# A change to a kernel

A Trainium2 kernel in Tile. Each change is traced through the code before it is run; then its result is given, and at the end why.

## The inputs

From the reference program:

~~~python
kernel_name = 'mk_gps_d1_gnn_r8_0d03de'
~~~

The reference program's inputs, by name, type and shape:

~~~text
x: float32 [6250, 256]
src: int32 [100000]
dst: int32 [100000]
L0_gnn_W1: float32 [256, 256]
L0_gnn_b1: float32 [256]
L0_gnn_W2: float32 [256, 256]
L0_gnn_b2: float32 [256]
L0_mix_kln_weight: float32 [8, 1, 32]
L0_mix_kln_bias: float32 [8, 1, 32]
L0_mix_vln_weight: float32 [8, 1, 32]
L0_mix_vln_bias: float32 [8, 1, 32]
L0_ffn_gate_w: float32 [256, 8]
L0_ffn_gate_b: float32 [8]
L0_ffn_w1: float32 [8, 256, 1024]
L0_ffn_b1: float32 [8, 1024]
L0_ffn_w2: float32 [8, 1024, 256]
L0_ffn_b2: float32 [8, 256]
~~~

## The kernel

This version passes the check below. Parts that the changes do not touch are left out, as marked.

~~~python
from contextlib import ExitStack
import concourse.bass as bass
import concourse.tile as tile
from concourse import mybir
from concourse._compat import with_exitstack
F32 = mybir.dt.float32
BF16 = mybir.dt.bfloat16
F32R = mybir.dt.float32r
I32 = mybir.dt.int32
AF = mybir.ActivationFunctionType
OP = mybir.AluOpType
AX = mybir.AxisListType
ET = mybir.EngineType
P = 128
N = 6250
D = 256
NT = 49
LAST = N - (NT - 1) * P
G = 7
NG = NT // G
DZ = 2 * D
DW = DZ + 2
E_N = 100000
KTOP = 1 << 30
SR, SG = 98, 8
SW = SG * P
REM = E_N - (SR - 1) * SW
PSRC = 54 * P
PAD = 224.0
NB = NT
J0 = 24
JP = J0 // 2
NC = JP + 1
GT = 9
GE = GT * P
NW = NB * NC
BW = 256
NK = (NW + P) // P
NKB = -(-NK * P // NC)
SRT = (SR + 2) * SW
NSC = (E_N + P - 1) // P
AW = D + 2
RW = 2 * D + 2
NOV = (NT + 1) * P
H, HC = 8, 32
NE, F = 8, 1024
FC = F // P
CAP = 977
SLOTS = NE * CAP
CT = (CAP + P - 1) // P
CLAST = CAP - (CT - 1) * P
EPS = 1e-5
NZ = 16
MIX = 0.6
NR = 3
FMAX = 3.4028234663852886e38
def rows(t):
    return P if t < NT - 1 else LAST
@with_exitstack
def gnn_mix_moe_kernel(ctx: ExitStack, tc: tile.TileContext, x, src, dst, w1t, b1g, w2t, b2g,
                       kw, kb, vw, vb, gate_w, gate_b, fw1, fb1, fw2, fb2, out):
    nc = tc.nc
    dram = ctx.enter_context(tc.tile_pool(name="dram", bufs=1, space=bass.MemoryType.DRAM))
    z_d = dram.tile([NT * P, DZ], F32, name="z_d")
    srt_d = dram.tile([SRT], I32, name="srt_d")
    half_d = dram.tile([SR * SW // BW, BW], F32, name="half_d")
    low_d = dram.tile([NKB * NC], I32, name="low_d")
    st_d = dram.tile([64 * NC, 1], I32, name="st_d")
    ovf_d = dram.tile([NOV, AW], F32, name="ovf_d")
    buf_d = dram.tile([SLOTS + NT * P, RW], F32, name="buf_d")
    const = ctx.enter_context(tc.tile_pool(name="const", bufs=1))
    jp = const.tile([P, P], I32, name="jp")
    nc.gpsimd.iota(jp, pattern=[[1, P]], base=0, channel_multiplier=-1)
    ident = const.tile([P, P], F32, name="ident")
    nc.vector.tensor_scalar(ident, jp, 0.0, None, op0=OP.is_equal)
    before = const.tile([P, P], BF16, name="before")
    nc.vector.tensor_scalar(before, jp, 0.0, None, op0=OP.is_gt)
    minus = const.tile([P, P], F32R, name="minus")
    nc.vector.tensor_scalar(minus, ident, -1.0, None, op0=OP.mult)
    ones_b = const.tile([P, P], BF16, name="ones_b")
    nc.vector.memset(ones_b, 1.0)
    ones_f = const.tile([P, P], F32, name="ones_f")
    nc.vector.memset(ones_f, 1.0)
    iot = const.tile([P, 2 * P], I32, name="iot")
    nc.gpsimd.iota(iot, pattern=[[1, 2 * P]], base=0, channel_multiplier=0)
    lane = const.tile([P, P], F32, name="lane")
    nc.vector.tensor_copy(lane, iot[:, :P])
    rev = const.tile([P, NE], F32, name="rev")
    nc.vector.tensor_scalar(rev, iot[:, :NE], -1.0, float(NE), op0=OP.mult, op1=OP.add)
    tok_i = const.tile([P, NT], I32, name="tok_i")
    nc.gpsimd.iota(tok_i, pattern=[[P, NT]], base=SLOTS, channel_multiplier=1)
    tok = const.tile([P, NT], F32, name="tok")
    nc.vector.tensor_copy(tok, tok_i)
    num = const.tile([P, NT], F32, name="num")
    nc.vector.tensor_scalar(num, tok, -float(SLOTS), None, op0=OP.add)
    eps = const.tile([P, 1], F32, name="eps")
    nc.vector.memset(eps, EPS)
    mv1 = const.tile([P, NT, 2], F32, name="mv1")
    rs1 = const.tile([P, NT], F32, name="rs1")
    nm1 = const.tile([P, NT], F32, name="nm1")
    st_r = const.tile([1, NW + 1], I32, name="st_r")
    nscan = const.tile([1, 1], I32, name="nscan")
    gw = const.tile([P, 2, NE], F32, name="gw")
    gb = const.tile([P, NE], F32, name="gb")
    fb1_s = const.tile([P, NE * FC], F32, name="fb1_s")
    wc = const.tile([P, 2, D], F32, name="wc")
    bias = const.tile([P, D], F32, name="bias")
    kwc = const.tile([P, 2], F32, name="kwc")
    kbc = const.tile([P, 2], F32, name="kbc")
    vwr = const.tile([P, D], F32, name="vwr")
    vbr = const.tile([P, D], F32, name="vbr")
    zs_ = ExitStack()
    z_p = zs_.enter_context(tc.tile_pool(name="z", bufs=1))
    z_s = z_p.tile([P, J0, DW], F32R, name="z_s")
    def load_x(t, t0, n):
        full = n if t0 + n < NT else n - 1
        if full < n:
            nc.vector.memset(t[:, n - 1, :], 0.0)
        if full:
            nc.sync.dma_start(t[:, :full, :],
                              x[t0 * P:(t0 + full) * P, :].rearrange("(t p) d -> p t d", p=P))
        if full < n:
            nc.sync.dma_start(t[:LAST, n - 1, :], x[(NT - 1) * P:, :])
    with tc.tile_pool(name="early", bufs=1) as ep, tc.tile_pool(name="work", bufs=2) as wp, \
            tc.tile_pool(name="eps", bufs=1, space=bass.MemoryType.PSUM) as pp:
        s_i = ep.tile([SR, SW], I32, name="s_i")
        d_i = ep.tile([SR, SW], I32, name="d_i")
# ... lines 128 to 132 left out
        w2s = ep.tile([P, 2, D], F32, name="w2s")
# ... lines 134 to 136 left out
        bias2 = ep.tile([P, D], F32, name="bias2")
# ... lines 138 to 145 left out
        nc.scalar.dma_start(fb1_s, fb1)
        zero = ep.tile([P, RW], F32, name="zero")
        nc.gpsimd.memset(zero, 0.0)
        nc.gpsimd.memset(zero[:, RW - 1:], float(NT * P))
        nz = SLOTS // P
        nc.scalar.dma_start(buf_d[:nz * P, :].rearrange("(t p) d -> p t d", p=P),
                            zero[:, None, :].to_broadcast([P, nz, RW]))
        nc.scalar.dma_start(buf_d[nz * P:SLOTS, :], zero[:SLOTS - nz * P, :])
        nc.scalar.dma_start(ovf_d.rearrange("(t p) d -> p t d", p=P),
                            zero[:, None, :AW].to_broadcast([P, NT + 1, AW]))
        padk = ep.tile([2, SW], F32, name="padk")
# ... lines 157 to 159 left out
        kx = ep.tile([SR, SW], F32, name="kx")
        ky = ep.tile([SR, SW], F32, name="ky")
# ... lines 162 to 167 left out
        less_mean = ep.tile([P, P], F32, name="less_mean")
# ... lines 169 to 172 left out
        vu = ep.tile([P, G * 2, P + 1], F32, name="vu")
        nc.gpsimd.memset(vu[:, :, P:], 1.0)
        vh = vu[:, :, :P].rearrange("p k (h e) -> p k h e", e=HC)
        pS = pp.tile([P, 2, P + 2], F32, name="pS")
        xs, us = [], []
        def finish(g, u):
            nc.scalar.activation(vu[:, :, :P], u, AF.Square)
            hs = [P, G * 2, P // HC]
            sd = wp.tile(hs, F32, name="sd")
# ... lines 182 to 190 left out
        def mixer():
            for g in range(NG):
                gs = slice(g * G, (g + 1) * G)
                for n in range(len(xs), min(g + 3, NG)):
                    xs.append(wp.tile([P, G, D], F32, name="xg", bufs=3))
                    load_x(xs[n], n * G, G)
                xg = xs[g]
                st6 = wp.tile([P, G, 6], F32, name="st6")
# ... lines 199 to 206 left out
                u = ep.tile([P, G * 2, P], F32, name="u", bufs=2)
                for t in range(G):
# ... lines 209 to 212 left out
                    zr = z_s[:, tt, :] if tt < J0 else wp.tile([P, DW], F32R, name="zr", bufs=3)
                    xn = wp.tile([P, D], F32, name="xn")
                    nc.scalar.activation(xn, xg[:, t, :], AF.Identity, scale=rs1[:, tt:tt + 1],
                                         bias=nm1[:, tt:tt + 1])
                    pT = pp.tile([P, 2, P], F32, name="pT")
                    for c in range(2):
                        nc.tensor.transpose(pT[:, c, :], xn[:, c * P:(c + 1) * P], ident)
                    xT = wp.tile([P, 2, P], F32, name="xT")
                    nc.scalar.copy(xT, pT)
                    pz = pp.tile([P, D], F32, name="pz", bufs=2)
# ... lines 223 to 228 left out
                    pu = pp.tile([P, 2, P], F32, name="pz", bufs=2)
# ... lines 230 to 238 left out
        def tick():
            nonlocal due
            due += MIX
            while due >= 1:
                due -= 1
                next(pieces, None)
        cur, oth = kx, ky
        HS = SW // 2
        halves = (slice(0, HS), slice(HS, SW))
        def pairs(a, b, j, mirror=False):
            a = a.rearrange("r (m q) -> r m q", q=2 * j)
            b = b.rearrange("r (m q) -> r m q", q=2 * j)
            lo, hi = a[:, :, :j], a[:, :, j:]
            if mirror:
                hi = hi[:, :, ::-1]
            nc.vector.tensor_tensor(b[:, :, :j], lo, hi, op=OP.min)
            nc.vector.tensor_tensor(b[:, :, j:], lo, hi, op=OP.max)
        def step(j, mirror=False):
            nonlocal cur, oth
            pairs(cur, oth, j, mirror)
            cur, oth = oth, cur
            tick()
        def last_steps():
            nonlocal cur, oth
            for hf in halves:
                a, b = cur, oth
                for j in (4, 2, 1):
                    pairs(a[:, hf], b[:, hf], j)
                    a, b = b, a
                tick()
            cur, oth = oth, cur
# ... lines 270 to 274 left out
        def class_starts():
# ... lines 276 to 279 left out
            heads = wp.tile([SR, SR, SW // BW], F32, name="heads", bufs=1)
# ... lines 281 to 283 left out
            pf = pp.tile([P, SG, P], F32, name="pn")
            pf = pf.rearrange("p g r -> p (g r)")[:, :nq]
            nc.tensor.matmul(pf, ones_f[:SR, :], heads.rearrange("r a g -> r (a g)"), start=True, stop=True)
            below = wp.tile([P, NK, nq], BF16, name="below", bufs=1)
            nc.vector.tensor_tensor(below, pf[:, None, :].to_broadcast([P, NK, nq]),
                                    lowk[:, :, None].to_broadcast([P, NK, nq]), op=OP.is_lt)
            blk = wp.tile([P, 2, NK], F32, name="blk", bufs=1)
# ... lines 291 to 293 left out
            bi = wp.tile([P, 2, NK], I32, name="bi", bufs=1)
            nc.vector.tensor_copy(bi[:, 0, :], blk[:, 0, :])
            nc.vector.tensor_scalar(bi[:, 1, :], blk[:, 1, :], float(na), None, op0=OP.add)
            at = wp.tile([P, 2, NK], F32, name="at", bufs=1)
            for h in range(2):
                kb = wp.tile([P, NK, BW], F32, name="kb", bufs=1)
# ... lines 300 to 306 left out
            st_i = wp.tile([P, NK], I32, name="st_i", bufs=1)
# ... lines 308 to 311 left out
            size = wp.tile([1, NB, NC], F32, name="size", bufs=1)
            nc.vector.tensor_tensor(size.rearrange("o b c -> o (b c)"), st_r[:, 1:], st_r[:, :NW], op=OP.subtract)
            nc.vector.tensor_scalar(size[:, :, NC - 1:], size[:, :, NC - 1:], float(P - GE), None, op0=OP.add)
            most = wp.tile([1, 1], F32, name="most", bufs=1)
            nc.vector.tensor_reduce(most, size.rearrange("o b c -> o (b c)"), AX.X, OP.max)
            nc.vector.tensor_scalar(nscan, most, float(P), float(NSC), op0=OP.is_gt, op1=OP.mult)
        low_i = ep.tile([NKB, NC], I32, name="low_i")
        nc.gpsimd.iota(low_i, pattern=[[1, NC]], base=0, channel_multiplier=32)
        nc.vector.tensor_scalar(low_i, low_i, 15, KTOP, op0=OP.logical_shift_left, op1=OP.bitwise_or)
        nc.sync.dma_start(low_d.rearrange("(b c) -> b c", c=NC), low_i)
        lowk = ep.tile([P, NK], F32, name="lowk")
        nc.sync.dma_start(lowk.bitcast(I32), low_d[:NK * P].rearrange("(p k) -> p k", k=NK))
        for q in range(1, 8):
            B = 1 << q
            h = B // 2
            pn = pp.tile([P, SG, P], F32, name="pn")
            pr = pp.tile([P, SG, P], F32, name="pr")
# ... lines 329 to 334 left out
            c, o = (ep.tile([P, SG, SR], F32, name=f"c{i}") for i in range(2))
            low = wp.tile([P, SG, 64], F32, name="low", bufs=1)
# ... lines 337 to 379 left out
            pt = pp.tile([P, SG, P], F32, name="pn")
            lo = wp.tile([SR, SG, P // 2], F32, name="lo", bufs=1)
# ... lines 382 to 400 left out
        for _ in pieces:
            pass
        nc.vector.tensor_add(bias, bias, bias2)
        for c in range(2):
            cs = slice(c * P, (c + 1) * P)
            kwc1, kbc1 = kwc[:, c:c + 1], kbc[:, c:c + 1]
            su = ep.tile([P, P], F32, name="su")
            nc.vector.tensor_scalar(su, ones_f, pS[:, c, P:P + 1], None, op0=OP.mult)
            psr = pp.tile([P, P], F32, name="pz", bufs=2)
            nc.tensor.matmul(psr, su, ident, start=True, stop=True)
            a = ep.tile([P, P], F32, name=f"a{c}")
# ... lines 412 to 414 left out
            k1 = ep.tile([P, 2], F32, name=f"k1{c}")
# ... lines 416 to 424 left out
        for r0, r1 in ((0, 96), (96, SR)):
            nc.sync.dma_start(srt_d[r0 * SW:r1 * SW].rearrange("(r w) -> r w", w=SW), cur.bitcast(I32)[r0:r1])
    def add_rows(ps, lhsT, z, first, last):
        nc.tensor.matmul(ps[:, :AW], lhsT, z[:, D:], start=first, stop=False, skip_group_check=True)
        nc.tensor.matmul(ps[:, :D], lhsT, z[:, :D], start=False, stop=last, skip_group_check=True)
    nit = nc.values_load(nscan[0:1, 0:1], min_val=0, max_val=NSC,
                         skip_runtime_bounds_check_because="zero or NSC by its arithmetic")
    with tc.tile_pool(name="over", bufs=1) as op, \
            tc.tile_pool(name="ops", bufs=1, space=bass.MemoryType.PSUM) as pp:
        own = op.tile([P, 1], I32, name="own")
        nc.gpsimd.iota(own, pattern=[[0, 1]], base=NT * P, channel_multiplier=1)
        ownf = op.tile([P, 1], F32, name="ownf")
        nc.vector.tensor_copy(ownf, own)
        rank = op.tile([P, 1], F32, name="rank")
        nc.vector.tensor_scalar(rank, ownf, -float(NT * P), None, op0=OP.add)
        with tc.For_i(0, nit) as i:
            key = op.tile([P, 1], I32, name="key")
            nc.sync.dma_start(key, srt_d[bass.ds(i * P, P)].rearrange("(p o) -> p o", o=1))
            ngb = op.tile([P, 1], I32, name="ngb")
            nc.vector.tensor_scalar(ngb, key, 7, (1 << 13) - 1, op0=OP.logical_shift_right, op1=OP.bitwise_and)
            bk = op.tile([P, 1], I32, name="bk")
            nc.vector.tensor_scalar(bk, key, 20, 63, op0=OP.logical_shift_right, op1=OP.bitwise_and)
            sr = op.tile([P, 1], I32, name="sr")
            nc.vector.tensor_scalar(sr, key, P - 1, None, op0=OP.bitwise_and)
            nc.vector.scalar_tensor_tensor(sr, bk, float(P), sr, op0=OP.mult, op1=OP.add)
            cl = op.tile([P, 1], I32, name="cl")
            nc.vector.tensor_scalar(cl, ngb, 8, None, op0=OP.logical_shift_right)
            cf = op.tile([P, 1], F32, name="cf")
            nc.vector.tensor_scalar(cf, cl, float(NC - 1), None, op0=OP.min)
            room = op.tile([P, 1], F32, name="room")
# ... lines 455 to 457 left out
            first = op.tile([P, 1], I32, name="first")
# ... lines 459 to 461 left out
            on = op.tile([P, 1], F32, name="on")
            nc.vector.tensor_tensor(on, room, rank, op=OP.is_le)
            real = op.tile([P, 1], F32, name="real")
            nc.vector.tensor_scalar(real, sr, float(NT * P), None, op0=OP.is_lt)
            nc.vector.tensor_mul(on, on, real)
            tf = op.tile([P, 1], F32, name="tf")
# ... lines 468 to 470 left out
            ti = op.tile([P, 1], I32, name="ti")
            nc.vector.tensor_copy(ti, tf)
            wide = op.tile([P, P], F32, name="wide")
            nc.vector.tensor_scalar(wide, ones_f, tf, None, op0=OP.mult)
            pw = pp.tile([P, P], F32, name="pw")
            nc.tensor.transpose(pw, wide, ident)
            eqo = op.tile([P, P], F32R, name="eqo")
            nc.vector.tensor_scalar(eqo, pw, tf, None, op0=OP.is_equal)
            zo = op.tile([P, DW], F32R, name="zo")
# ... lines 480 to 482 left out
            po = pp.tile([P, AW], F32, name="po")
            add_rows(po, eqo, zo, True, True)
            so = op.tile([P, AW], F32, name="so")
# ... lines 486 to 491 left out
    def expert_weights(e):
        wp = wgt[e % 2]
        w1e = wp.tile([P, 2, F], F32, name="w1e")
        nc.scalar.dma_start(w1e, fw1[e].rearrange("(c p) f -> p c f", p=P))
        w2e = wp.tile([P, FC, D], F32, name="w2e")
        nc.scalar.dma_start(w2e, fw2[e].rearrange("(c p) d -> p c d", p=P))
        b2e = wp.tile([P, D], F32, name="b2e")
        nc.scalar.dma_start(b2e, fb2[e:e + 1, :].to_broadcast([P, D]))
        return w1e, w2e, b2e
    with tc.tile_pool(name="gather", bufs=1) as ap_, tc.tile_pool(name="gwork", bufs=2) as wp, \
            tc.tile_pool(name="gps", bufs=1, space=bass.MemoryType.PSUM) as pp:
        tl_ = ExitStack()
        lane_p = pp.tile([P, 2 * P], F32, name="lane_p")
        nc.vector.tensor_copy(lane_p, iot)
        base = ap_.tile([P, NW], I32, name="base")
        nc.gpsimd.iota(base, pattern=[[32, NB], [1, NC]], base=0, channel_multiplier=0)
        nc.vector.tensor_scalar(base, base, 15, KTOP, op0=OP.logical_shift_left, op1=OP.bitwise_or)
# ... lines 509 to 511 left out
        def windows(b):
            n = batch_of[b]
            i = b - batches[n][0]
            if not i:
                keys[n] = (ap_.tile([P, G, GT], I32, name="kg", bufs=2),
                           ap_.tile([G * NC, P], I32, name="kc", bufs=2))
# ... lines 518 to 524 left out
        def decode(n_):
            b0, nb = batches[n_]
            kg, kc = keys.pop(n_)
            idx = ap_.tile([P, G, GT], I32, name="idx", bufs=2)
            nc.vector.tensor_scalar(idx[:, :nb], kg[:, :nb], 7, (1 << 13) - 1, op0=OP.logical_shift_right,
                                    op1=OP.bitwise_and)
            pk = pp.tile([P, G * NC], F32, name="pc", bufs=2)
            n = nb * NC
            nc.tensor.transpose(pk[:, :n], kc.bitcast(F32)[:n], ident[:n, :n])
            ci = ap_.tile([P, G * NC], I32, name="ci", bufs=2)
            nvl = ap_.tile([P, G * NC], F32, name="nvl", bufs=2)
            sll = ap_.tile([P, G * NC], F32, name="sll", bufs=2)
# ... lines 537 to 542 left out
            sn = ap_.tile([P, G, GT], I32, name="sn", bufs=2)
# ... lines 544 to 547 left out
            lf = ap_.tile([P, G, GT], F32, name="lf", bufs=2)
# ... lines 549 to 555 left out
        for i in range(NZ):
            zt = ap_.tile([P, DW], F32R, name=f"zb{i}")
            nc.gpsimd.memset(zt.bitcast(F32)[:, DZ:], 1.0)
            zb.append(zt)
        def one_hots(b):
            idx, lf, nvl, sll = dec.pop(b)
            on = wp.tile([P, JP, 2 * P], BF16, name="on")
            nc.vector.tensor_tensor(on, lane_p[:, None, :].to_broadcast([P, JP, 2 * P]),
                                    nvl.to_broadcast([P, JP, 2 * P]), op=OP.is_equal)
            od = wp.tile([P, JP, P], BF16, name="od")
            nc.vector.tensor_tensor(od, lane_p[:, None, :P].to_broadcast([P, JP, P]),
                                    sll.to_broadcast([P, JP, P]), op=OP.is_equal)
            og = wp.tile([P, GT, P], F32R, name="og")
            nc.vector.tensor_tensor(og, lane_p[:, None, :P].to_broadcast([P, GT, P]),
                                    lf.to_broadcast([P, GT, P]), op=OP.is_equal)
            return idx, on, od, og
        listed, used = [], [0]
        def gathers():
            while listed and listed[0][0] < used[0] + NZ:
                n, i = listed.pop(0)
                nc.gpsimd.indirect_dma_start(
                    out=zb[n % NZ].bitcast(F32)[:, :DZ], out_offset=None, in_=z_d,
                    in_offset=bass.IndirectOffsetOnAxis(ap=i, axis=0))
        def counts(on, od, j0):
            n = min(4, J0 - j0)
            pc = pp.tile([P, 4, P], F32, name="pc", bufs=2)
            for j in range(j0, j0 + n):
                nc.tensor.matmul(pc[:, j - j0, :], on[:, j // 2, (j % 2) * P:(j % 2 + 1) * P],
                                 od[:, j // 2, :], start=True, stop=True, skip_group_check=True)
            cn = wp.tile([P, 4, P], F32R, name="cn", bufs=3)
            nc.scalar.copy(cn[:, :n, :], pc[:, :n, :])
            return cn
        def transposed(x_, name):
            pT = lp.tile([P, 2, P], F32, name="pT")
            for c in range(2):
                nc.tensor.transpose(pT[:, c, :], x_[:, c * P:(c + 1) * P], ident)
            xT = wp.tile([P, 2, P], F32, name=name)
            nc.scalar.copy(xT, pT)
            return xT
        wgt = [ctx.enter_context(tc.tile_pool(name="wgt0", bufs=1, side="right"))]
        ahead = [expert_weights(0)]
        ebase = ap_.tile([P, NT + 1, NE], F32, name="ebase")
        nc.vector.memset(ebase[:, 0, :], 0.0)
        lp = tl_.enter_context(tc.tile_pool(name="lps", bufs=1, space=bass.MemoryType.PSUM))
# ... lines 600 to 602 left out
        def inputs(b):
            k = group_of[b]
            if b == groups[k][0]:
                tokens[k] = (wp.tile([P, G, RW], F32, name="row", bufs=NR),
                             wp.tile([P, G, 6], F32, name="st6"), wp.tile([P, G, 2], F32, name="mv"))
            t = b - groups[k][0]
            load_x(tokens[k][0][:, t:t + 1, D:2 * D], b, 1)
            ovs[b] = wp.tile([P, AW], F32, name="ov", bufs=3)
            nc.sync.dma_start(ovs[b], ovf_d[b * P:(b + 1) * P, :])
        def place(b):
            k = group_of[b]
            return tokens[k], b - groups[k][0]
        def normed(b):
            (row, _, _), t = place(b)
            xn = wp.tile([P, D], F32, name="xn")
            nc.scalar.activation(xn, row[:, t, D:2 * D], AF.Identity, scale=rs1[:, b:b + 1],
                                 bias=nm1[:, b:b + 1])
            xTs[b] = transposed(xn, "xT")
        def projected(b):
            (row, _, _), t = place(b)
            xt = row[:, t, D:2 * D]
            py = lp.tile([P, D], F32, name="py")
            xT = xTs.pop(b)
            for c in range(2):
                nc.tensor.matmul(py, xT[:, c, :], wc[:, c, :], start=(c == 0), stop=(c == 1))
            nc.vector.tensor_add(xt, xt, bias)
            nc.vector.tensor_add(xt, xt, py)
        def meaned(b, pa):
            (row, st6, mv), t = place(b)
            xt = row[:, t, D:2 * D]
            ov = ovs.pop(b)
            nc.vector.tensor_add(ov, ov, pa)
            rc = wp.tile([P, 1], F32, name="rc", bufs=4)
            nc.vector.tensor_scalar(rc, ov[:, D:D + 1], 1.0, None, op0=OP.max)
            nc.vector.reciprocal(rc, rc)
            nc.vector.scalar_tensor_tensor(xt, ov[:, :D], rc, xt, op0=OP.mult, op1=OP.add)
            nc.vector.bn_stats(st6[:, t, :], xt)
            nc.vector.bn_aggr(mv[:, t, :], st6[:, t, :])
        def gate_pieces(k):
# ... lines 642 to 645 left out
            rs = wp.tile([P, G], F32, name="rs")
            nc.scalar.activation(rs[:, :n], mv[:, :n, 1], AF.Sqrt, bias=eps)
            nc.vector.reciprocal(rs[:, :n], rs[:, :n])
            lgr = lp.tile([P, 3, G * NE], F32, name="lgr")
            lgp = lgr[:, 0, :].rearrange("p (t e) -> p t e", e=NE)
            rkp = lgr[:, 1:, :]
# ... lines 652 to 660 left out
            def work(name, dt=F32):
                return wp.tile([P, G, NE], dt, name=name)[:, :n]
            def small(name, dt=F32):
                return wp.tile([P, G], dt, name=name)[:, :n]
# ... lines 665 to 677 left out
            nc.vector.tensor_tensor(lg, lg, mxb, op=OP.subtract)
# ... lines 679 to 694 left out
            nc.vector.tensor_mul(row[:, :n, RW - 2], prb, kept)
            nc.vector.tensor_copy(row[:, :n, RW - 1], num[:, gs])
            first = small("first")
            nc.vector.tensor_scalar(first, sel, -float(CAP), float(NE * CAP), op0=OP.mult, op1=OP.add)
            sl = small("sl")
            nc.vector.scalar_tensor_tensor(sl, pos, float(CAP - 1), first, op0=OP.min, op1=OP.add)
            nc.vector.tensor_sub(sl, sl, tok[:, gs])
            nc.vector.tensor_mul(sl, sl, kept)
            slot_s = small("slot_s", I32)
            nc.vector.tensor_add(slot_s, sl, tok[:, gs])
            yield
            for t in range(n):
                r = rows(g0 + t)
                st = nc.gpsimd.indirect_dma_start(
                    out=buf_d, out_offset=bass.IndirectOffsetOnAxis(ap=slot_s[:r, t:t + 1], axis=0),
                    in_=row[:r, t, :], in_offset=None)
                tc.declare_no_dep(st.ins, group="dispatch", reason="each token has a row of its own")
                tc.add_to_no_dep_group("dispatch", st.ins)
                yield
            full = n if g0 + n < NT else n - 1
# ... lines 715 to 721 left out
        for b in range(-1, NB):
# ... lines 723 to 742 left out
            pa = pp.tile([P, AW], F32, name="pa", bufs=2)
# ... lines 744 to 775 left out
    with tc.tile_pool(name="wgt1", bufs=1) as w1_, tc.tile_pool(name="ffn", bufs=2) as wp, \
            tc.tile_pool(name="fps", bufs=1, space=bass.MemoryType.PSUM) as pp:
        wgt.append(w1_)
        ahead.append(expert_weights(1))
        for e in range(NE):
            w1e, w2e, b2e = ahead.pop(0)
            bt = wp.tile([P, CT, RW], F32, name="bt")
            r0 = e * CAP
            rl = r0 + (CT - 1) * P
            nc.sync.dma_start(bt[:, :CT - 1, :], buf_d[r0:rl, :].rearrange("(t p) d -> p t d", p=P))
            nc.sync.dma_start(bt[:CLAST, CT - 1, :], buf_d[rl:r0 + CAP, :])
            bT = wp.tile([P, 2, CAP], F32, name="bT")
            for t in range(CT):
                n = P if t < CT - 1 else CLAST
                pT = pp.tile([P, 2, P], F32, name="pT", bufs=2)
                for c in range(2):
                    nc.tensor.transpose(pT[:, c, :n], bt[:n, t, c * P:(c + 1) * P], ident[:n, :n])
                nc.vector.tensor_copy(bT[:, :, t * P:t * P + n], pT[:, :, :n])
            hm = wp.tile([P, FC, CAP], F32, name="hm")
            half = (CAP + 1) // 2
            for f in range(FC):
                for c0, c1 in ((0, half), (half, CAP)):
                    pu = pp.tile([P, half], F32, name="pu", bufs=3)
                    for c in range(2):
                        nc.tensor.matmul(pu[:, :c1 - c0], w1e[:, c, f * P:(f + 1) * P], bT[:, c, c0:c1],
                                         start=(c == 0), stop=(c == 1))
                    nc.scalar.activation(hm[:, f, c0:c1], pu[:, :c1 - c0], AF.Relu,
                                         bias=fb1_s[:, e * FC + f:e * FC + f + 1])
            tki = wp.tile([P, CT], I32, name="tki")
            nc.vector.tensor_copy(tki[:, :CT - 1], bt[:, :CT - 1, RW - 1])
            nc.vector.tensor_copy(tki[:CLAST, CT - 1:], bt[:CLAST, CT - 1:, RW - 1])
            for t in range(CT):
                n = P if t < CT - 1 else CLAST
                pd = pp.tile([P, D], F32, name="pd", bufs=2)
                for f in range(FC):
                    nc.tensor.matmul(pd[:n], hm[:, f, t * P:t * P + n], w2e[:, f, :], start=(f == 0),
                                     stop=(f == FC - 1))
                yt = wp.tile([P, D], F32, name="yt", bufs=3)
                nc.vector.tensor_add(yt[:n], pd[:n], b2e[:n])
                nc.vector.tensor_scalar(yt[:n], yt[:n], bt[:n, t, RW - 2:RW - 1], None, op0=OP.mult)
                lim = wp.tile([P, D], F32, name="lim", bufs=3)
                low = wp.tile([P, D], F32, name="low")
                ok = wp.tile([P, D], I32, name="ok")
                nc.vector.tensor_scalar(lim[:n], yt[:n], FMAX, 1e4, op0=OP.is_gt, op1=OP.mult)
                nc.vector.tensor_scalar(low[:n], yt[:n], -FMAX, 1e4, op0=OP.is_lt, op1=OP.mult)
                nc.vector.tensor_sub(lim[:n], lim[:n], low[:n])
                nc.vector.tensor_scalar(ok[:n], yt[:n], 0.0, 0.0, op0=OP.mult, op1=OP.is_equal)
                nc.vector.copy_predicated(lim[:n], ok[:n], yt[:n])
                nc.vector.tensor_add(lim[:n], lim[:n], bt[:n, t, D:2 * D])
                st = nc.gpsimd.indirect_dma_start(
                    out=out, out_offset=bass.IndirectOffsetOnAxis(ap=tki[:n, t:t + 1], axis=0),
                    in_=lim[:n], in_offset=None, bounds_check=N - 1, oob_is_err=False)
                tc.declare_no_dep(st.ins, group="result", reason="each token has one slot")
                tc.add_to_no_dep_group("result", st.ins)
            if e + 2 < NE:
                ahead.append(expert_weights(e + 2))
_IN = [
# ... lines 833 to 841 left out
_LAY = {
# ... lines 843 to 847 left out
def kernel(**inputs):
# ... lines 849 to 853 left out
    for name, given, lay in _IN:
        a = _np.ascontiguousarray(_LAY[lay](_np.asarray(inputs[given])))
        arrays[f"in_{name}_dram"] = a
        args[name] = nc.dram_tensor(f"in_{name}_dram", a.shape, mybir.dt.from_np(a.dtype),
                                    kind="ExternalInput").ap()
    out = nc.dram_tensor("out_dram", (N, D), F32, kind="ExternalOutput").ap()
# ... lines 860 to 864 left out
~~~

## The check

Each version is built for the chip and then run in the instruction-level simulator with its race detector on. The run must end, and the outputs must be finite and agree with the reference within bounds. A version can fail by a data race, a semaphore race, a deadlock, NaN or inf, wrong values, a read of memory that it has not written, or a refusal by the build. The simulator fills memory that was never written with NaN and refuses most reads of bytes that still belong to an earlier tile. Tile gives a tile its slot at its first write; tiles of one tag take their slots in the order in which the code first writes them, while other ready work may be reordered; a deadlock over slots is found when the kernel is built.

## Change 1, to the kernel above

~~~diff
--- before.py
+++ after.py
@@ -40,17 +40,18 @@
 SRT = (SR + 2) * SW
 NSC = (E_N + P - 1) // P
 AW = D + 2
-RW = 2 * D + 2
+RW = 2 * D + 1
 NOV = (NT + 1) * P
 H, HC = 8, 32
 NE, F = 8, 1024
 FC = F // P
 CAP = 977
-SLOTS = NE * CAP
-CT = (CAP + P - 1) // P
-CLAST = CAP - (CT - 1) * P
+ET_ = -(-CAP // P)
+SP_ = ET_ // 2
+NS = 32
+S0 = 24
 EPS = 1e-5
-NZ = 16
+NZ = 13
 MIX = 0.6
 NR = 3
 FMAX = 3.4028234663852886e38
@@ -67,7 +68,7 @@
     low_d = dram.tile([NKB * NC], I32, name="low_d")
     st_d = dram.tile([64 * NC, 1], I32, name="st_d")
     ovf_d = dram.tile([NOV, AW], F32, name="ovf_d")
-    buf_d = dram.tile([SLOTS + NT * P, RW], F32, name="buf_d")
+    buf_d = dram.tile([(NT + 1) * P, RW], F32, name="buf_d")
     const = ctx.enter_context(tc.tile_pool(name="const", bufs=1))
     jp = const.tile([P, P], I32, name="jp")
     nc.gpsimd.iota(jp, pattern=[[1, P]], base=0, channel_multiplier=-1)
@@ -88,11 +89,21 @@
     rev = const.tile([P, NE], F32, name="rev")
     nc.vector.tensor_scalar(rev, iot[:, :NE], -1.0, float(NE), op0=OP.mult, op1=OP.add)
     tok_i = const.tile([P, NT], I32, name="tok_i")
-    nc.gpsimd.iota(tok_i, pattern=[[P, NT]], base=SLOTS, channel_multiplier=1)
-    tok = const.tile([P, NT], F32, name="tok")
-    nc.vector.tensor_copy(tok, tok_i)
-    num = const.tile([P, NT], F32, name="num")
-    nc.vector.tensor_scalar(num, tok, -float(SLOTS), None, op0=OP.add)
+    nc.gpsimd.iota(tok_i, pattern=[[P, NT]], base=0, channel_multiplier=1)
+    none = const.tile([P, NT], F32, name="none")
+    nc.vector.tensor_scalar(none, tok_i, float(N), 1000.0, op0=OP.is_ge, op1=OP.mult)
+    is_tok = const.tile([P, 1], F32, name="is_tok")
+    nc.vector.tensor_scalar(is_tok, none[:, NT - 1:], 0.0, None, op0=OP.is_equal)
+    prow = const.tile([P, 1], F32, name="prow")
+    nc.vector.tensor_copy(prow, tok_i[:, :1])
+    tnum = const.tile([P, NT], F32, name="tnum")
+    nc.vector.tensor_scalar(tnum, iot[:, :NT], 1.0, None, op0=OP.add)
+    cj = const.tile([P, 2], F32, name="cj")
+    for j in range(2):
+        nc.vector.tensor_scalar(cj[:, j:j + 1], prow, -float(j), None, op0=OP.add)
+    idx_s = const.tile([P, 2 * NS], I32, name="idx_s")
+    tki_s = const.tile([P, 2 * NS], I32, name="tki_s")
+    exp_s = const.tile([1, NS + 1], I32, name="exp_s")
     eps = const.tile([P, 1], F32, name="eps")
     nc.vector.memset(eps, EPS)
     mv1 = const.tile([P, NT, 2], F32, name="mv1")
@@ -102,7 +113,6 @@
     nscan = const.tile([1, 1], I32, name="nscan")
     gw = const.tile([P, 2, NE], F32, name="gw")
     gb = const.tile([P, NE], F32, name="gb")
-    fb1_s = const.tile([P, NE * FC], F32, name="fb1_s")
     wc = const.tile([P, 2, D], F32, name="wc")
     bias = const.tile([P, D], F32, name="bias")
     kwc = const.tile([P, 2], F32, name="kwc")
@@ -143,14 +153,10 @@
         nc.scalar.dma_start(vbr, vb[None, :].to_broadcast([P, D]))
         nc.scalar.dma_start(gw, gate_w.rearrange("(c p) e -> p c e", p=P))
         nc.scalar.dma_start(gb, gate_b[None, :].to_broadcast([P, NE]))
-        nc.scalar.dma_start(fb1_s, fb1)
         zero = ep.tile([P, RW], F32, name="zero")
         nc.gpsimd.memset(zero, 0.0)
-        nc.gpsimd.memset(zero[:, RW - 1:], float(NT * P))
-        nz = SLOTS // P
-        nc.scalar.dma_start(buf_d[:nz * P, :].rearrange("(t p) d -> p t d", p=P),
-                            zero[:, None, :].to_broadcast([P, nz, RW]))
-        nc.scalar.dma_start(buf_d[nz * P:SLOTS, :], zero[:SLOTS - nz * P, :])
+        nc.scalar.dma_start(buf_d[:P, :], zero)
+        nc.scalar.dma_start(buf_d[NT * P + LAST:, :], zero[LAST:, :])
         nc.scalar.dma_start(ovf_d.rearrange("(t p) d -> p t d", p=P),
                             zero[:, None, :AW].to_broadcast([P, NT + 1, AW]))
         padk = ep.tile([2, SW], F32, name="padk")
@@ -489,15 +495,16 @@
             nc.gpsimd.indirect_dma_start(out=ovf_d, out_offset=bass.IndirectOffsetOnAxis(ap=ti, axis=0),
                                          in_=so, in_offset=None)
             nc.vector.tensor_scalar(rank, rank, float(P), None, op0=OP.add)
-    def expert_weights(e):
-        wp = wgt[e % 2]
+    def expert_weights(wp, e):
         w1e = wp.tile([P, 2, F], F32, name="w1e")
-        nc.scalar.dma_start(w1e, fw1[e].rearrange("(c p) f -> p c f", p=P))
+        nc.sync.dma_start(w1e, fw1[bass.ds(e, 1)].rearrange("e (c p) f -> p (e c) f", p=P))
         w2e = wp.tile([P, FC, D], F32, name="w2e")
-        nc.scalar.dma_start(w2e, fw2[e].rearrange("(c p) d -> p c d", p=P))
+        nc.sync.dma_start(w2e, fw2[bass.ds(e, 1)].rearrange("e (c p) d -> p (e c) d", p=P))
+        b1e = wp.tile([P, FC], F32, name="b1e")
+        nc.sync.dma_start(b1e, fb1[:, bass.ds(e * FC, FC)])
         b2e = wp.tile([P, D], F32, name="b2e")
-        nc.scalar.dma_start(b2e, fb2[e:e + 1, :].to_broadcast([P, D]))
-        return w1e, w2e, b2e
+        nc.sync.dma_start(b2e, fb2[bass.ds(e, 1), :].to_broadcast([P, D]))
+        return w1e, w2e, b1e, b2e
     with tc.tile_pool(name="gather", bufs=1) as ap_, tc.tile_pool(name="gwork", bufs=2) as wp, \
             tc.tile_pool(name="gps", bufs=1, space=bass.MemoryType.PSUM) as pp:
         tl_ = ExitStack()
@@ -592,14 +599,16 @@
             xT = wp.tile([P, 2, P], F32, name=name)
             nc.scalar.copy(xT, pT)
             return xT
-        wgt = [ctx.enter_context(tc.tile_pool(name="wgt0", bufs=1, side="right"))]
-        ahead = [expert_weights(0)]
-        ebase = ap_.tile([P, NT + 1, NE], F32, name="ebase")
+        weights = {0: expert_weights(ctx.enter_context(tc.tile_pool(name="wgt0", bufs=1, side="right")), 0)}
+        ebase = const.tile([P, NT + 1, NE], F32, name="ebase")
         nc.vector.memset(ebase[:, 0, :], 0.0)
         lp = tl_.enter_context(tc.tile_pool(name="lps", bufs=1, space=bass.MemoryType.PSUM))
         groups = [(g * G, G) for g in range(NG - 1)] + [(NT - 7, 4), (NT - 3, 3)]
         group_of = [k for k, (_, n) in enumerate(groups) for _ in range(n)]
         tokens, ovs, xTs, gate = {}, {}, {}, {}
+        LG = 3 * G * NE
+        places = const.tile([P, 2 * NE * ET_], F32, name="places")
+        nc.vector.memset(places, 0.0)
         def inputs(b):
             k = group_of[b]
             if b == groups[k][0]:
@@ -646,9 +655,9 @@
             rs = wp.tile([P, G], F32, name="rs")
             nc.scalar.activation(rs[:, :n], mv[:, :n, 1], AF.Sqrt, bias=eps)
             nc.vector.reciprocal(rs[:, :n], rs[:, :n])
-            lgr = lp.tile([P, 3, G * NE], F32, name="lgr")
-            lgp = lgr[:, 0, :].rearrange("p (t e) -> p t e", e=NE)
-            rkp = lgr[:, 1:, :]
+            lgr = lp.tile([P, LG + 2 * NE * ET_], F32, name="lgr")
+            lgp = lgr[:, :G * NE].rearrange("p (t e) -> p t e", e=NE)
+            rkp = lgr[:, G * NE:LG].rearrange("p (i c) -> p i c", i=2)
             for t in range(n):
                 nc.vector.tensor_scalar(hn[:, t, :], row[:, t, D:2 * D], mv[:, t, 0:1], rs[:, t:t + 1],
                                         op0=OP.subtract, op1=OP.mult)
@@ -675,6 +684,8 @@
             oh = work("ohe", BF16)
             nc.vector.tensor_tensor(oh, rev[:, None, :].to_broadcast(shape),
                                     sel[:, :, None].to_broadcast(shape), op=OP.is_equal)
+            if g0 + n == NT:
+                nc.vector.tensor_scalar(oh[:, n - 1, :], oh[:, n - 1, :], is_tok, None, op0=OP.mult)
             nc.vector.tensor_tensor(lg, lg, mxb, op=OP.subtract)
             nc.scalar.activation(lg, lg, AF.Exp)
             prb = small("prb")
@@ -692,26 +703,42 @@
             nc.vector.tensor_reduce(pos, pv, AX.X, OP.add)
             kept = small("kept")
             nc.vector.tensor_scalar(kept, pos, float(CAP), None, op0=OP.is_lt)
-            nc.vector.tensor_mul(row[:, :n, RW - 2], prb, kept)
-            nc.vector.tensor_copy(row[:, :n, RW - 1], num[:, gs])
-            first = small("first")
-            nc.vector.tensor_scalar(first, sel, -float(CAP), float(NE * CAP), op0=OP.mult, op1=OP.add)
-            sl = small("sl")
-            nc.vector.scalar_tensor_tensor(sl, pos, float(CAP - 1), first, op0=OP.min, op1=OP.add)
-            nc.vector.tensor_sub(sl, sl, tok[:, gs])
-            nc.vector.tensor_mul(sl, sl, kept)
-            slot_s = small("slot_s", I32)
-            nc.vector.tensor_add(slot_s, sl, tok[:, gs])
+            nc.vector.tensor_mul(row[:, :n, RW - 1], prb, kept)
+            hi = small("hi")
+            nc.vector.tensor_scalar(hi, pos, float(CAP), 1000.0, op0=OP.is_ge, op1=OP.mult)
+            nc.vector.tensor_add(hi, hi, none[:, gs])
+            nc.vector.scalar_tensor_tensor(hi, sel, -float(ET_), hi, op0=OP.mult, op1=OP.add)
+            pi = small("pi", I32)
+            nc.vector.tensor_copy(pi, pos)
+            qi = small("qi", I32)
+            nc.vector.tensor_scalar(qi, pi, 7, None, op0=OP.logical_shift_right)
+            qf = small("qf")
+            nc.vector.tensor_copy(qf, qi)
+            nc.vector.scalar_tensor_tensor(hi, qf, float(NE * ET_), hi, op0=OP.add, op1=OP.add)
+            nc.vector.tensor_scalar(pi, pi, P - 1, None, op0=OP.bitwise_and)
+            lo = small("lo")
+            nc.vector.tensor_copy(lo, pi)
+            full = n if g0 + n < NT else n - 1
+            r0 = (g0 + 1) * P
+            nc.sync.dma_start(buf_d[r0:r0 + full * P, :].rearrange("(t p) d -> p t d", p=P), row[:, :full, :])
+            if full < n:
+                nc.sync.dma_start(buf_d[NT * P:NT * P + LAST, :], row[:LAST, n - 1, :])
             yield
+            pa_ = wp.tile([P, G, P], BF16, name="pa_", bufs=1)[:, :n]
+            nc.vector.tensor_tensor(pa_, lane_p[:, None, :P].to_broadcast([P, n, P]),
+                                    lo[:, :, None].to_broadcast([P, n, P]), op=OP.is_equal)
+            nt = NE * ET_
+            pe_ = wp.tile([P, G, nt], BF16, name="pe_", bufs=1)[:, :n]
+            nc.vector.tensor_tensor(pe_, lane_p[:, None, :nt].to_broadcast([P, n, nt]),
+                                    hi[:, :, None].to_broadcast([P, n, nt]), op=OP.is_equal)
+            pb_ = wp.tile([P, G, 2, nt], BF16, name="pb_", bufs=1)[:, :n]
+            nc.vector.tensor_scalar(pb_[:, :, 0, :], pe_, prow, None, op0=OP.mult)
+            nc.vector.tensor_tensor(pb_[:, :, 1, :], pe_, tnum[:, gs, None].to_broadcast([P, n, nt]), op=OP.mult)
             for t in range(n):
-                r = rows(g0 + t)
-                st = nc.gpsimd.indirect_dma_start(
-                    out=buf_d, out_offset=bass.IndirectOffsetOnAxis(ap=slot_s[:r, t:t + 1], axis=0),
-                    in_=row[:r, t, :], in_offset=None)
-                tc.declare_no_dep(st.ins, group="dispatch", reason="each token has a row of its own")
-                tc.add_to_no_dep_group("dispatch", st.ins)
-                yield
-            full = n if g0 + n < NT else n - 1
+                nc.tensor.matmul(lgr[:, LG:], pa_[:, t, :], pb_[:, t].rearrange("p a c -> p (a c)"), start=(t == 0),
+                                 stop=(t == n - 1), skip_group_check=True)
+            nc.vector.tensor_add(places, places, lgr[:, LG:])
+            yield
             nc.sync.dma_start(out[g0 * P:(g0 + full) * P, :].rearrange("(t p) d -> p t d", p=P),
                               row[:, :full, D:2 * D])
             if full < n:
@@ -773,62 +800,125 @@
                 pass
         tl_.close()
     zs_.close()
-    with tc.tile_pool(name="wgt1", bufs=1) as w1_, tc.tile_pool(name="ffn", bufs=2) as wp, \
-            tc.tile_pool(name="fps", bufs=1, space=bass.MemoryType.PSUM) as pp:
-        wgt.append(w1_)
-        ahead.append(expert_weights(1))
-        for e in range(NE):
-            w1e, w2e, b2e = ahead.pop(0)
-            bt = wp.tile([P, CT, RW], F32, name="bt")
-            r0 = e * CAP
-            rl = r0 + (CT - 1) * P
-            nc.sync.dma_start(bt[:, :CT - 1, :], buf_d[r0:rl, :].rearrange("(t p) d -> p t d", p=P))
-            nc.sync.dma_start(bt[:CLAST, CT - 1, :], buf_d[rl:r0 + CAP, :])
-            bT = wp.tile([P, 2, CAP], F32, name="bT")
-            for t in range(CT):
-                n = P if t < CT - 1 else CLAST
-                pT = pp.tile([P, 2, P], F32, name="pT", bufs=2)
+    with tc.tile_pool(name="table", bufs=1) as tp, tc.tile_pool(name="wgt", bufs=3) as wgt, \
+            tc.tile_pool(name="ffn", bufs=2) as wp, tc.tile_pool(name="fps", bufs=1, space=bass.MemoryType.PSUM) as pp:
+        def row_of(name, n=NE):
+            return tp.tile([P, n], F32, name=name)
+        cnt, cum = row_of("cnt"), row_of("cum")
+        nc.vector.tensor_scalar(cnt, ebase[:, NT, :], float(CAP), float(2 * P - 1), op0=OP.min, op1=OP.add)
+        cni = tp.tile([P, NE], I32, name="cni")
+        nc.vector.tensor_copy(cni, cnt)
+        nc.vector.tensor_scalar(cni, cni, 8, None, op0=OP.logical_shift_right)
+        nc.vector.tensor_copy(cum, cni)
+        nc.vector.tensor_scalar(cum[:, :1], cum[:, :1], 1.0, None, op0=OP.max)
+        for e in range(1, NE):
+            nc.vector.tensor_add(cum[:, e:e + 1], cum[:, e:e + 1], cum[:, e - 1:e])
+        gone = tp.tile([P, NS, NE], F32, name="gone")
+        nc.vector.tensor_tensor(gone, cum[:, None, :].to_broadcast([P, NS, NE]),
+                                lane[:, :NS, None].to_broadcast([P, NS, NE]), op=OP.is_le)
+        exp_f, beg, col = row_of("exp_f", NS), row_of("beg", NS), row_of("col", NS)
+        nc.vector.tensor_reduce(exp_f, gone, AX.X, OP.add)
+        nc.vector.tensor_mul(gone, gone, cum[:, None, :].to_broadcast([P, NS, NE]))
+        nc.vector.tensor_reduce(beg, gone, AX.X, OP.max)
+        nc.vector.tensor_sub(beg, lane[:, :NS], beg)
+        nc.vector.scalar_tensor_tensor(col, exp_f, float(SP_), beg, op0=OP.mult, op1=OP.add)
+        nc.vector.tensor_scalar(col, col, 2.0, None, op0=OP.mult)
+        nc.vector.tensor_scalar(exp_s[:, :NS], exp_f[:1, :], float(NE - 1), None, op0=OP.min)
+        nc.vector.tensor_copy(exp_s[:, NS:], cum[:1, NE - 1:])
+        nt = NE * ET_
+        pick = tp.tile([P, NS, 2], F32, name="pick")
+        nc.vector.tensor_tensor(pick[:nt], col[:nt, :, None].to_broadcast([nt, NS, 2]),
+                                cj[:nt, None, :].to_broadcast([nt, NS, 2]), op=OP.is_equal)
+        plc = tp.tile([P, nt], F32, name="plc")
+        nc.vector.scalar_tensor_tensor(plc, places[:, nt:], float(P), places[:, :nt], op0=OP.mult, op1=OP.add)
+        pT = pp.tile([P, 2, P], F32, name="pT")
+        nc.tensor.transpose(pT[:nt, 0, :], plc, ident)
+        plT = tp.tile([P, P], F32, name="plT")
+        nc.vector.tensor_copy(plT[:nt], pT[:nt, 0, :])
+        nc.tensor.matmul(pT[:, 1, :2 * NS], plT[:nt], pick[:nt].rearrange("p s j -> p (s j)"), start=True, stop=True)
+        nc.vector.tensor_copy(idx_s, pT[:, 1, :2 * NS])
+        nc.vector.tensor_scalar(plT[:, :2 * NS], pT[:, 1, :2 * NS], float(P), float(2 * NT * P), op0=OP.is_lt,
+                                op1=OP.mult)
+        nc.vector.scalar_tensor_tensor(plT[:, :2 * NS], pT[:, 1, :2 * NS], -float(P), plT[:, :2 * NS], op0=OP.add,
+                                       op1=OP.add)
+        nc.vector.tensor_copy(tki_s, plT[:, :2 * NS])
+        bts, bTs, hms, experts = {}, {}, {}, {}
+        def fetch(s, n=4):
+            if s not in experts:
+                _, es = nc.values_load_multi_w_load_instructions(
+                    exp_s[0:1, s:s + n], engines=[ET.SP], min_val=0, max_val=NE - 1,
+                    skip_runtime_bounds_check_because="the number of an expert")
+                experts.update({s + i: e for i, e in enumerate(es)})
+            if s:
+                weights[s] = expert_weights(wgt, experts[s])
+            bts[s] = wp.tile([P, 2, RW], F32, name="bt", bufs=4)
+            for j in range(2):
+                nc.gpsimd.indirect_dma_start(
+                    out=bts[s][:, j, :], out_offset=None, in_=buf_d,
+                    in_offset=bass.IndirectOffsetOnAxis(ap=idx_s[:, 2 * s + j:2 * s + j + 1], axis=0))
+        def turned(s):
+            pT = pp.tile([P, 2, 2, P], F32, name="pB", bufs=2)
+            for j in range(2):
                 for c in range(2):
-                    nc.tensor.transpose(pT[:, c, :n], bt[:n, t, c * P:(c + 1) * P], ident[:n, :n])
-                nc.vector.tensor_copy(bT[:, :, t * P:t * P + n], pT[:, :, :n])
-            hm = wp.tile([P, FC, CAP], F32, name="hm")
-            half = (CAP + 1) // 2
+                    nc.tensor.transpose(pT[:, c, j, :], bts[s][:, j, c * P:(c + 1) * P], ident)
+            bTs[s] = wp.tile([P, 2, 2 * P], F32, name="bT")
+            nc.vector.tensor_copy(bTs[s], pT.rearrange("p c j q -> p c (j q)"))
+        def up(s):
+            w1e, _, b1e, _ = weights[s]
+            hms[s] = wp.tile([P, FC, 2 * P], F32, name="hm")
+            bT = bTs.pop(s)
             for f in range(FC):
-                for c0, c1 in ((0, half), (half, CAP)):
-                    pu = pp.tile([P, half], F32, name="pu", bufs=3)
-                    for c in range(2):
-                        nc.tensor.matmul(pu[:, :c1 - c0], w1e[:, c, f * P:(f + 1) * P], bT[:, c, c0:c1],
-                                         start=(c == 0), stop=(c == 1))
-                    nc.scalar.activation(hm[:, f, c0:c1], pu[:, :c1 - c0], AF.Relu,
-                                         bias=fb1_s[:, e * FC + f:e * FC + f + 1])
-            tki = wp.tile([P, CT], I32, name="tki")
-            nc.vector.tensor_copy(tki[:, :CT - 1], bt[:, :CT - 1, RW - 1])
-            nc.vector.tensor_copy(tki[:CLAST, CT - 1:], bt[:CLAST, CT - 1:, RW - 1])
-            for t in range(CT):
-                n = P if t < CT - 1 else CLAST
+                pu = pp.tile([P, 2 * P], F32, name="pu", bufs=3)
+                for c in range(2):
+                    nc.tensor.matmul(pu, w1e[:, c, f * P:(f + 1) * P], bT[:, c, :], start=(c == 0), stop=(c == 1))
+                nc.scalar.activation(hms[s][:, f, :], pu, AF.Relu, bias=b1e[:, f:f + 1])
+        def down(s):
+            _, w2e, _, b2e = weights.pop(s)
+            hm, bt = hms.pop(s), bts.pop(s)
+            for j in range(2):
                 pd = pp.tile([P, D], F32, name="pd", bufs=2)
                 for f in range(FC):
-                    nc.tensor.matmul(pd[:n], hm[:, f, t * P:t * P + n], w2e[:, f, :], start=(f == 0),
-                                     stop=(f == FC - 1))
+                    nc.tensor.matmul(pd, hm[:, f, j * P:(j + 1) * P], w2e[:, f, :], start=(f == 0), stop=(f == FC - 1))
                 yt = wp.tile([P, D], F32, name="yt", bufs=3)
-                nc.vector.tensor_add(yt[:n], pd[:n], b2e[:n])
-                nc.vector.tensor_scalar(yt[:n], yt[:n], bt[:n, t, RW - 2:RW - 1], None, op0=OP.mult)
+                nc.vector.tensor_add(yt, pd, b2e)
+                nc.vector.tensor_scalar(yt, yt, bt[:, j, RW - 1:RW], None, op0=OP.mult)
                 lim = wp.tile([P, D], F32, name="lim", bufs=3)
                 low = wp.tile([P, D], F32, name="low")
                 ok = wp.tile([P, D], I32, name="ok")
-                nc.vector.tensor_scalar(lim[:n], yt[:n], FMAX, 1e4, op0=OP.is_gt, op1=OP.mult)
-                nc.vector.tensor_scalar(low[:n], yt[:n], -FMAX, 1e4, op0=OP.is_lt, op1=OP.mult)
-                nc.vector.tensor_sub(lim[:n], lim[:n], low[:n])
-                nc.vector.tensor_scalar(ok[:n], yt[:n], 0.0, 0.0, op0=OP.mult, op1=OP.is_equal)
-                nc.vector.copy_predicated(lim[:n], ok[:n], yt[:n])
-                nc.vector.tensor_add(lim[:n], lim[:n], bt[:n, t, D:2 * D])
+                nc.vector.tensor_scalar(lim, yt, FMAX, 1e4, op0=OP.is_gt, op1=OP.mult)
+                nc.vector.tensor_scalar(low, yt, -FMAX, 1e4, op0=OP.is_lt, op1=OP.mult)
+                nc.vector.tensor_sub(lim, lim, low)
+                nc.vector.tensor_scalar(ok, yt, 0.0, 0.0, op0=OP.mult, op1=OP.is_equal)
+                nc.vector.copy_predicated(lim, ok, yt)
+                nc.vector.tensor_add(lim, lim, bt[:, j, D:2 * D])
                 st = nc.gpsimd.indirect_dma_start(
-                    out=out, out_offset=bass.IndirectOffsetOnAxis(ap=tki[:n, t:t + 1], axis=0),
-                    in_=lim[:n], in_offset=None, bounds_check=N - 1, oob_is_err=False)
-                tc.declare_no_dep(st.ins, group="result", reason="each token has one slot")
+                    out=out, out_offset=bass.IndirectOffsetOnAxis(ap=tki_s[:, 2 * s + j:2 * s + j + 1], axis=0),
+                    in_=lim, in_offset=None, bounds_check=N - 1, oob_is_err=False)
+                tc.declare_no_dep(st.ins, group="result", reason="each token has one place")
                 tc.add_to_no_dep_group("result", st.ins)
-            if e + 2 < NE:
-                ahead.append(expert_weights(e + 2))
+        for s in range(3):
+            fetch(s)
+        turned(0)
+        up(0)
+        for s in range(S0):
+            if s + 3 < S0:
+                fetch(s + 3)
+            if s + 1 < S0:
+                turned(s + 1)
+                up(s + 1)
+            down(s)
+        used_s = nc.values_load(exp_s[0:1, NS:], min_val=1, max_val=NS,
+                                skip_runtime_bounds_check_because="the number of pairs")
+        def rest(s, n):
+            with tc.If(used_s > s):
+                for i in range(s, s + n):
+                    fetch(i, n)
+                    turned(i)
+                    up(i)
+                    down(i)
+                if s + n < NS:
+                    rest(s + n, 2 if n < 4 and s + n + 2 < NS - 2 else NS - s - n)
+        rest(S0, 2)
 _IN = [
     ("x", "x", None), ("src", "src", None), ("dst", "dst", None),
     ("w1t", "L0_gnn_W1", "T"), ("b1g", "L0_gnn_b1", None),
~~~

### Trace

1. The diff, in order.
- Constants: `RW` 514→513; `NZ` 16→13; `SLOTS`/`CT` go; `ET_`=8, `SP_`=4, `NS`=32, `S0`=24 arrive.
- `buf_d`: 6400 rows, one per token, shifted by P.
- const pool: `tok`, `num`, `fb1_s` go; `none`, `is_tok`, `prow`, `tnum`, `cj`, `idx_s`, `tki_s`, `exp_s` arrive, later `ebase` and `places`.
- Zero fill of `buf_d`: its first P rows and the last 22.
- `expert_weights`: SP queue, dynamic expert, new tile `b1e`.
- `lgr`: 296 columns, one more matmul group.
- `gate_pieces`: dense row store and one-hot placement instead of the scatter.
- Last phase: table, 24 static pairs, then nested `tc.If`. PSUM tags pT, pB, pu, pd.

2. Rows of `buf_d`. LAST = 6250-6144 = 106. Group 0 has `r0`=128 and stores rows 128..1023. A middle group, g0=21, starts at 2816. The last has g0=46, n=3, full=2: rows 6016..6271, then `buf_d[NT * P:NT * P + LAST, :]` gives 6272..6377. Zeros cover 0..127 and 6378..6399 (`zero[LAST:, :]`, 22 rows). All 6400 rows are written exactly once, so the stores do not overlap. Column 512 is the gate, written by `tensor_mul(row[:, :n, RW - 1], prb, kept)` before the store; columns 256..511 are x. Columns 0..255 are `hn`, whose definition is left out, but the old scatter sent the same whole row.

3. Does `hi` name the right column? `rev` is 8-e, so `sel` is 8-e. -8·sel = -64+8e; adding qf+64 gives 8e+q. With pos=976, q=7; e=7 gives 63, below nt=64. A dropped token has at least 1000-64=936, and a pad row the same through `none`, so neither matches a lane of 0..63. A NaN is not introduced: the pad row's x part is zeroed by `load_x`, and `oh` is multiplied by a 0/1 `is_tok`.

4. Placement matmul. `pa_` [128 tokens,128 positions] is stationary, `pb_` [128 tokens, 2·64] moving, output [128,128] = `lgr[:, LG:]`, LG=168, 168+128=296 fp32 = 1184 B, inside one 2 KiB bank. bf16 holds p≤127, t+1≤49 and the one-hots exactly; one token per (position, column) makes the sum exact. Could `start=(t == 0)` damage logits or ranks in that bank? The Trainium skill (PSUM page) says the flag clears written-bits over bank and quadrants, not data. Those sums were already consumed to make `pos`, on which `pa_` depends, so no open group is lost. The next group's `lgr` waits for the `places` add. If two gate generators overlapped, that could block; the driver is left out, but the new generator has fewer pieces, so it ends no later per step.

5. Operands. `lane_p` is the sole PSUM input of each comparison; `places` add reads one PSUM input. Vector ops write `pb_` to SBUF. No GpSimd instruction takes PSUM. `places` is zeroed before the first gate.

6. Table. cnt = min(count,977)+255, shifted by 8: 0→0, 1→1, 977→4. Total pairs ≤ floor((6250+8·255)/256)=32 = NS; with an empty expert 0 forced to one, the rest are at most 28, giving 29. The count is `ebase[:, NT, :]`: its writer is left out; the NT+1 columns fit a running base with the total last. The `is_tok` mask follows the creation of `oh`, removing 22 pads from the total.

7. Numbers: cum=[4,7,...]. s=0: exp 0, beg 0, col 0. s=5: gone for e=0, exp 1, beg 1, col (4+1)·2=10, tiles 2 and 3 of expert 1. s at or past cum[7]: exp 8, col≥64, while r-j≤63, so no match and idx 0. `exp_s` clamps to 7. `cj` is p-j, so `pick` is 1 at r=col+j.

8. Indices. plc = 128·(t+1)+p, or 0. `transpose(pT[:nt, 0, :], plc, ident)` is [128,64]→[64,128]. The matmul has K=64, M=128, N=64, at most one nonzero per column. v=0 reads zero row 0; its `tki` is 12544-128=12416, above N-1, so it is skipped. v=128 gives token 0; v=6377 gives 6249. The matmul reads `plT` before the overwrite, which in turn reads the matmul's output.

9. PSUM in the last phase: pT 1, pB [P,2,2,P] exactly 2048 B ×2, pu 3, pd 2: 8 banks. It fits exactly, with the earlier PSUM pools closed.

10. Is there a slot cycle? `wgt` has 3 slots, pair 0 lives in `wgt0`. At s=0, fetch(3) takes the third slot. At s=1, fetch(4) wants w2e of pair 1, freed by down(1), which is later in code. down(1) needs weights 1, `hm`(1), `bt`(1), all fetched earlier; only the SP queue holds back, and nothing that down(1) needs sits behind that DMA. turned(2) and up(2) use pair 2, fetched already. The last static fetch, 23 at s=20, waits likewise on down(20). bt: fetch(4) needs bt(0), freed by down(0), earlier. hm: up(s+1) needs down(s-1), earlier. No cycle.

11. Expert registers: fetch(0) loads 0..3, fetch(4) 4..7, fetch(20) 20..23. rest(24,2), then 28<30 gives rest(26,2), then 30<30 is false, giving rest(28,4), whose columns 28..31 end before column 32. All weight DMAs with a register are on SP, where it is loaded. `fb1` offset 56+8=64 is in range. Blocks with `used_s > s` match the pair numbers; inside, each pair finishes before the next.

12. Order on DRAM. The gathers read `buf_d` after tracked writes; the old "dispatch" exemption is gone. In "result", members have disjoint tokens, as each token has one place; the base writes of `out` are not members, so they stay ordered before. The Trainium skill (DMA page) requires unique indices in a scatter; repeated 12416 entries exceed the bound and write nothing.

13. Space in the gather phase. Added: constants about 1564 B, pa_/pe_/pb_ 1792+896+1792=4480, small tiles 280, b1e 32: 6356. Freed: zb 3·2056=6168, fb1_s 256, tok/num 392, row 84, small 168: 7068. Net smaller; `ebase` only moves. The early phase grows about 2.5 KB; its total cannot be formed from the printed lines. The last phase drops the [P,8,977] buffers.

14. Ring of 13: a block consumes GT=9 gathered tiles, and `listed[0][0] < used[0] + NZ` admits all nine when `used` stands at the block's start. The use sites are left out.

15. Weighing: no printed line yields a fault. The riskiest new access is the gather of `buf_d` through `idx_s`, closed by the full coverage in step 2 and the zero row for empty places. Residual doubt lies in the hidden driver, the ring, early space and the nested If. The forecast is a pass.

Verdict before the run: it passes the check (chance of passing: 82 in 100).

### Result

The version passed the check. It also gave the right result on a Trainium2 chip.

## Why change 1 passed

A near version failed with a data race:

~~~text
RaceCondition: Single-core race (core 0)
WRITE(out_dram) without proper synchronization with prior op WRITE(out_dram) that updates DMASW7_49 to 944, but this WRITE only waited on DMASW7_49 >= 928. Both are SDMA packets (numbered per (queue, engine) ring, over the whole run, in the order their producers registered them): prior is packets on SWDGE queue 0 (qPoolDynamic) engines 6,7,8,9,10,11,12,13,14,15 (#467 on engine 0); current is packets on SWDGE queue 0 (qPoolDynamic) engines 0,1,2,3,4,5,6,7,8,9,10,11,12,13,14,15 (#468 on engine 0): the two DMAs spray these bytes over their engines differently (or the simulator does not know which [cut]
[cut]
~~~

From that version to this one:

~~~diff
--- before.py
+++ after.py
@@ -838,5 +838,5 @@
         nc.tensor.matmul(pT[:, 1, :2 * NS], plT[:nt], pick[:nt].rearrange("p s j -> p (s j)"), start=True, stop=True)
         nc.vector.tensor_copy(idx_s, pT[:, 1, :2 * NS])
-        nc.vector.tensor_scalar(plT[:, :2 * NS], pT[:, 1, :2 * NS], float(P), float(NT * P), op0=OP.is_lt,
+        nc.vector.tensor_scalar(plT[:, :2 * NS], pT[:, 1, :2 * NS], float(P), float(2 * NT * P), op0=OP.is_lt,
                                 op1=OP.mult)
         nc.vector.scalar_tensor_tensor(plT[:, :2 * NS], pT[:, 1, :2 * NS], -float(P), plT[:, :2 * NS], op0=OP.add,
~~~

The easiest place to break is the result scatter of empty places. Each static pair scatters 256 rows, and an unused place has value 0. The passing line gives `float(2 * NT * P)` = 12544 for values below P, and subtracting P leaves 12416. That exceeds `bounds_check=N - 1` = 6249, so with `oob_is_err=False` nothing is written. A real place holds 128 to 6377 and becomes token 0 to 6249, each with one place.

The near version used `float(NT * P)` = 6272. An empty place then became 6144, inside the bound and the row of a real token (tile 48, partition 0). Every empty place wrote there, although `declare_no_dep` had removed the ordering among the "result" scatters. The message reports two SWDGE writes of `out_dram`, the later waiting only for 928 where 944 was needed. It names no pair; likely both are such scatters, with at least one carrying empty places. An empty place could also overwrite that token's result, and its order is not run on a chip.

The deciding rule comes from the code: the exemption is sound only if in-bounds targets are disjoint. The message confirms the unordered write, and the DMA page says nothing orders DMAs across the 16 engines.

The trace in hindsight. The forecast was right. Step 8 decided it with 12544-128=12416 above 6249, and step 12 applied it to the exempted scatters. Step 15 ranks the gather of `buf_d` as riskiest, while the near run points to the scatter. Step 3's "at least 1000-64=936" drops the +64 of `float(NE * ET_)`; the least value is 1007 for a dropped token, whose q is at least 7, and 1000 for a pad row, and its conclusion stands. Steps 2, 3, 4, 6, 13 and 14 rested partly on left-out lines: `hn`, `sel`, the driver, the writer of `ebase`, early space and the ring. The pass settles, for the checked run, the space, the ring of 13 and the building of the nested `tc.If`.

To carry over. When a scatter with dependencies declared away gains padding entries, compute the padding's final index and compare it with the bounds check itself, not with the padded row count. Here 6144 hit a real row, while 12416 is skipped.
